# A change to a kernel

A Trainium2 kernel in Tile. Each change is traced through the code before it is run; then its result is given, and at the end why.

## The inputs

The reference program's inputs, by name, type and shape:

~~~text
x: float32 [6250, 64]
src: int32 [206250]
dst: int32 [206250]
edge_attr_64: float32 [206250, 64]
L0_gnn_W3: float32 [128, 64]
L0_gnn_b3: float32 [128]
L0_gnn_W4: float32 [64, 128]
L0_gnn_b4: float32 [64]
L2_gnn_mlp_w1: float32 [64, 64]
L2_gnn_mlp_b1: float32 [64]
L2_gnn_mlp_w2: float32 [64, 64]
L2_gnn_mlp_b2: float32 [64]
L2_gnn_Bw: float32 [64, 64]
L2_gnn_Bb: float32 [64]
L2_gnn_Cw: float32 [64, 64]
L2_gnn_Cb: float32 [64]
L2_gnn_pAw: float32 [64, 64]
L2_gnn_pAb: float32 [64]
L2_gnn_pBw: float32 [64, 64]
L2_gnn_pBb: float32 [64]
~~~

## The kernel

This version passes the check below. Parts that the changes do not touch are left out, as marked.

~~~python
from contextlib import ExitStack
import concourse.bass as bass
import concourse.tile as tile
from concourse import mybir
from concourse.masks import make_identity, make_lower_triangular
from concourse._compat import with_exitstack
F32 = mybir.dt.float32
BF16 = mybir.dt.bfloat16
FP16 = mybir.dt.float16
I32 = mybir.dt.int32
AF = mybir.ActivationFunctionType
OP = mybir.AluOpType
AX = mybir.AxisListType
P = 128
N = 6250
D = 64
NB = 49
NP = NB * P
CB = 7
NC = NB // CB
W = CB * P
E = 206250
J = 8
G = -(-E // (P * J))
# ... lines 25 to 27 left out
NT = 4
# ... lines 29 to 54 left out
):
    nc = tc.nc
    PSUM = bass.MemoryType.PSUM
    const = ctx.enter_context(tc.tile_pool(name="const", bufs=1))
    dram = ctx.enter_context(tc.tile_pool(name="dram", bufs=1, space=bass.MemoryType.DRAM))
# ... lines 60 to 63 left out
    sums = [dram.tile([NP + P, D], F32, name=f"sums{k}") for k in range(NT)]
    Vp_dram = dram.tile([NP, D], F32, name="Vp_dram")
    ident = const.tile([P, P], F32, name="ident")
    make_identity(nc, ident)
    earlier = const.tile([P, P], BF16, name="earlier")
    make_lower_triangular(nc, earlier, val=1.0, diag=False)
    lane = const.tile([P, P], BF16, name="lane")
    nc.gpsimd.iota(lane, pattern=[[1, P]], base=0, channel_multiplier=0,
                   allow_small_or_imprecise_dtypes=True)
    spare_line = const.tile([P, 1], I32, name="spare_line")
    nc.gpsimd.iota(spare_line, pattern=[[1, 1]], base=NA, channel_multiplier=1)
    spare_row = const.tile([P, 1], I32, name="spare_row")
    nc.gpsimd.iota(spare_row, pattern=[[1, 1]], base=NP, channel_multiplier=1)
# ... lines 77 to 80 left out
    X = const.tile([P, NB, D], F32, name="X")
# ... lines 82 to 102 left out
    W3_sb = const.tile([P, D], F32, name="W3_sb")
    nc.scalar.dma_start(W3_sb, W3)
    W4_sb = const.tile([D, P], F32, name="W4_sb")
# ... lines 106 to 112 left out
    BC = const.tile([P, 4 * D], F32, name="BC")
# ... lines 114 to 127 left out
    W3T = const.tile([D, P], F32, name="W3T")
    W4T = const.tile([P, D], F32, name="W4T")
    deg_dst = const.tile([P, NB], F32, name="deg_dst")
# ... lines 131 to 137 left out
    with ExitStack() as ph:
        zpool = ph.enter_context(tc.tile_pool(name="zpool", bufs=1))
        ipool = ph.enter_context(tc.tile_pool(name="ipool", bufs=1))
# ... lines 141 to 160 left out
        T = G * J
        s = src_i.rearrange("p g j -> p (g j)")
        d = dst_i.rearrange("p g j -> p (g j)")
        def ints(name):
            return ipool.tile([P, T], I32, name=name)
# ... lines 166 to 174 left out
        nc.vector.scalar_tensor_tensor(line, s_lo, float(NB), s_hi, op0=OP.mult, op1=OP.add)
        nc.vector.scalar_tensor_tensor(line, chunk, float(NP - 1), line, op0=OP.mult, op1=OP.add)
        nc.vector.scalar_tensor_tensor(line, line, float(CB), d_hi, op0=OP.mult, op1=OP.add)
# ... lines 178 to 182 left out
        digits = {}
        for name, v in (("s_hi", s_hi), ("s_lo", s_lo), ("d_hi", d_hi), ("d_lo", d_lo),
                        ("part", part)):
            digits[name] = ipool.tile([P, T], BF16, name=name + "_b")
# ... lines 187 to 195 left out
            row = bw.tile([P, P * J], I32, name="row")
# ... lines 197 to 201 left out
            before = bw.tile([P, J], I32, name="before")
# ... lines 203 to 227 left out
    node = ctx.enter_context(tc.tile_pool(name="node", bufs=1))
    stat = ctx.enter_context(tc.tile_pool(name="stat", bufs=2))
    def over_features(v, n=NB):
        return v.unsqueeze(2).to_broadcast([P, n, D])
# ... lines 232 to 235 left out
        nc.vector.tensor_scalar(t, deg, float(loops), 1.0, op0=OP.add, op1=OP.max)
# ... lines 237 to 243 left out
    norm0 = inverse_root(deg_dst, 1, "norm0")
    norm1 = inverse_root(deg_src, 0, "norm1")
    norm3 = inverse_root(deg_dst, 0, "norm3")
    def normed(scale=None):
        m = stat.tile([P, NB], F32, name="m")
        nc.vector.tensor_reduce(m, X, axis=AX.X, op=OP.add)
        nc.vector.tensor_scalar_mul(m, m, 1.0 / D)
        H = node.tile([P, NB, D], F32, name="H")
# ... lines 252 to 255 left out
        nc.vector.tensor_reduce(v, q, axis=AX.X, op=OP.add)
        nc.scalar.activation(v, v, AF.Sqrt, bias=eps, scale=1.0 / D)
        nc.vector.reciprocal(v, v)
        nc.vector.scalar_tensor_tensor(H, H, 0.0, over_features(v), op0=OP.max, op1=OP.mult)
# ... lines 260 to 264 left out
    def blocks(c):
        return slice(c * CB, (c + 1) * CB)
# ... lines 267 to 275 left out
        p = psum.tile([P, CB, D], F32, name="p_node")
# ... lines 277 to 287 left out
            p = psum.tile([D, 2, 512], F32, name="p_sum")
# ... lines 289 to 302 left out
            p = psum.tile([D, W], F32, name="p_sum")
# ... lines 304 to 321 left out
    with ExitStack() as ph:
        apool = ph.enter_context(tc.tile_pool(name="apool", bufs=3))
        wpool = ph.enter_context(tc.tile_pool(name="wpool", bufs=2))
        H, U = normed(norm0)
        U2 = node.tile([P, NB, D], F32, name="U", bufs=2)
        with tc.tile_pool(name="ps0", bufs=1, space=PSUM) as psum:
            def hidden(c, y):
                z = wpool.tile([P, CB, D], F32, name="z")
                nc.vector.tensor_add(z, y, U[:, blocks(c), :])
                nc.vector.tensor_mul(z, z, over_features(norm0[:, blocks(c)], CB))
                zT = to_features(wpool, psum, z, 0)
                h = wpool.tile([P, W], F32, name="h")
                p_h = psum.tile([P, W], F32, name="p_h")
                for lo, hi in PIECES:
                    nc.tensor.matmul(p_h[:, lo:hi], W3T, zT[:, lo:hi], start=True, stop=True)
                    nc.scalar.activation(h[:, lo:hi], p_h[:, lo:hi], AF.Relu, bias=b3_c)
                p_v = psum.tile([P, CB, D], F32, name="p_node")
                for k in range(CB):
                    nc.tensor.matmul(p_v[:, k, :], h[:, k * P:(k + 1) * P], W4T,
                                     start=True, stop=True)
                nc.vector.tensor_mul(U2[:, blocks(c), :], p_v,
                                     over_features(norm0[:, blocks(c)], CB))
# ... lines 344 to 351 left out
        H, U = normed(norm1)
        with tc.tile_pool(name="ps1", bufs=1, space=PSUM) as psum:
# ... lines 354 to 358 left out
        H, _ = normed()
        with tc.tile_pool(name="ps2", bufs=2, space=PSUM) as psum:
            for c in range(NC):
                hT = to_features(wpool, psum, H, c)
                aT = wpool.tile([D, W], F32, name="aT")
                for lo, hi in PIECES:
                    p_a = psum.tile([D, 512], F32, name="p_a")
# ... lines 366 to 376 left out
    with ExitStack() as ph:
        mpool = ph.enter_context(tc.tile_pool(name="mpool", bufs=3))
        ps_a = ph.enter_context(tc.tile_pool(name="ps_a", bufs=1, space=PSUM))
        ps_b = ph.enter_context(tc.tile_pool(name="ps_b", bufs=2, space=PSUM))
# ... lines 381 to 387 left out
        def messages(g, v):
# ... lines 389 to 406 left out
            p_bc = ps_b.tile([P, 2, 4, 2, D], F32, name="p_bc", bufs=1)
# ... lines 408 to 414 left out
            gate = mpool.tile([P, J, D], F32, name="gate")
# ... lines 416 to 428 left out
            before = mpool.tile([P, J], I32, name="before")
# ... lines 430 to 433 left out
            p_s = ps_b.tile([P, J, D], F32, name="p_s")
# ... lines 435 to 464 left out
    with ExitStack() as ph:
        apool = ph.enter_context(tc.tile_pool(name="apool", bufs=3))
        wpool = ph.enter_context(tc.tile_pool(name="wpool", bufs=2))
        psum = ph.enter_context(tc.tile_pool(name="ps3", bufs=2, space=PSUM))
        H, U = normed(norm3)
# ... lines 470 to 497 left out
NG = NP // 2
GC = -(-NG // P)
GB = 32
GQ = 2
CW = 448
CS = NP // CW
OF_CHUNK = ((0, 4), (4, CB))
SG = 8
# ... lines 506 to 508 left out
    per = N / E
# ... lines 510 to 517 left out
def fast(ctx, tc, bad, x, src, dst, edge_attr, W3, b3, W4, b4, w1, b1, w2, b2, Bw, Bb, Cw, Cb,
         pAw, pAb, pBw, pBb, out):
    nc = tc.nc
    PSUM = bass.MemoryType.PSUM
    const = ctx.enter_context(tc.tile_pool(name="const", bufs=1))
    dram = ctx.enter_context(tc.tile_pool(name="dram", bufs=1, space=bass.MemoryType.DRAM))
# ... lines 524 to 529 left out
    degs = dram.tile([GC * 2 * P], F32, name="degs")
    Vp_dram = dram.tile([NP, D], F32, name="Vp_dram")
    ident = const.tile([P, P], F32, name="ident")
    make_identity(nc, ident)
    ident_b = const.tile([P, P], BF16, name="ident_b")
    nc.vector.tensor_copy(ident_b, ident)
    twice = const.tile([P, D], F32, name="twice")
# ... lines 537 to 555 left out
    node = ctx.enter_context(tc.tile_pool(name="node", bufs=1, reuse_waits="tile"))
    stat = ctx.enter_context(tc.tile_pool(name="stat", bufs=2, reuse_waits="tile"))
    deg_dst = const.tile([P, NB], F32, name="deg_dst")
    missed = const.tile([P, 3], F32, name="missed")
    def blocks(c):
        return slice(c * CB, (c + 1) * CB)
    def over_features(v, n=CB):
        return v.unsqueeze(2).to_broadcast([P, n, D])
# ... lines 564 to 567 left out
        nc.vector.tensor_scalar(t, deg, float(loops), 1.0, op0=OP.add, op1=OP.max)
# ... lines 569 to 577 left out
        nc.vector.tensor_reduce(m, X_c, axis=AX.X, op=OP.add)
# ... lines 579 to 583 left out
        nc.vector.tensor_reduce(v, q, axis=AX.X, op=OP.add)
        nc.scalar.activation(v, v, AF.Sqrt, bias=eps, scale=1.0 / D)
        nc.vector.reciprocal(v, v)
        nc.vector.scalar_tensor_tensor(h, h, 0.0, over_features(v), op0=OP.max, op1=OP.mult)
    def of_nodes(pool):
        return pool.tile([P, NB, 3, D], BF16, name="U3")
    def split(u, U3, c):
        u3 = U3[:, blocks(c), :, :]
        nc.scalar.activation(u3[:, :, 0, :], u, AF.Copy)
        r = stat.tile([P, CB, D], F32, name="r")
        nc.vector.tensor_sub(r, u, u3[:, :, 0, :])
        nc.scalar.activation(u3[:, :, 1, :], r, AF.Copy)
        nc.vector.tensor_sub(u3[:, :, 2, :], r, u3[:, :, 1, :])
# ... lines 597 to 605 left out
            p = psum.tile([P, 512], F32, name="p_node")
# ... lines 607 to 611 left out
        p = psum.tile([P, 512], F32, name="p_node").rearrange("p (b f) -> p b f", f=D)
# ... lines 613 to 615 left out
    def spread(p, U3, b, at_block, w, first=0, n=NB):
# ... lines 617 to 621 left out
    X = node.tile([P, NB, D], F32, name="X")
    apart = ctx.enter_context(ExitStack())
    early = ExitStack()
    early_pool = early.enter_context(tc.tile_pool(name="early_pool", bufs=1, reuse_waits="tile"))
    def first_stage(ph):
        ipool = ph.enter_context(tc.tile_pool(name="ipool", bufs=1, reuse_waits="tile"))
        rpool = ph.enter_context(tc.tile_pool(name="rpool", bufs=3, reuse_waits="tile"))
        spool = ph.enter_context(tc.tile_pool(name="spool", bufs=3, side="right", reuse_waits="tile"))
        psum = ph.enter_context(tc.tile_pool(name="ps0", bufs=1, space=PSUM, reuse_waits="tile"))
# ... lines 631 to 634 left out
        with tc.tile_pool(name="dpool", bufs=1, reuse_waits="tile") as dpool:
# ... lines 636 to 641 left out
            nc.scalar.dma_start(X, x.rearrange("(b p) f -> p b f", p=P))
# ... lines 643 to 650 left out
            nc.vector.tensor_scalar(beyond, ident[:, P - 1:P], float(2 ** 16), None, op0=OP.mult)
            pads = dst_i[:, K1 - (EP - E):]
            nc.vector.tensor_scalar(pads, pads, beyond, None, op0=OP.add)
# ... lines 654 to 657 left out
            nc.vector.scalar_tensor_tensor(pair[:, :, 0], dst_i, float(NB), hi,
                                           op0=OP.mult, op1=OP.add)
            nc.vector.tensor_copy(pair[:, :, 1], src_i)
            nc.sync.dma_start(pairs[:EP, :].rearrange("(p k) t -> p k t", p=P), pair)
            nc.sync.dma_start(pairs[EP:, :].rearrange("(o e) t -> o (e t)", o=1), none)
        W3_sb = ipool.tile([P, P], F32, name="W3_sb")
        for k in range(2):
            nc.scalar.dma_start(W3_sb[:, k * D:(k + 1) * D], W3)
        W4_sb = ipool.tile([D, P], F32, name="W4_sb")
        nc.scalar.dma_start(W4_sb, W4)
        b3_c = column(b3, 1, "b3_c")
        b4_r = rows(b4, "b4_r")
        W3T = const.tile([P, P], F32, name="W3T")
        W4T = const.tile([P, D], F32, name="W4T")
# ... lines 672 to 677 stand in the diff
        turns = ipool.tile([P, 2 * NB, GQ], BF16, name="turns")
        nc.gpsimd.iota(turns, pattern=[[1, NB], [NB, 2], [0, GQ]], base=0, channel_multiplier=0,
                       allow_small_or_imprecise_dtypes=True)
        begin = ipool.tile([P, GC], F32, name="begin")
        begin_i = ipool.tile([P, GC], I32, name="begin_i")
        exact_i = ipool.tile([P, GC], I32, name="exact_i")
        junk = ipool.tile([P, P], F32, name="junk")
        key = ipool.tile([P, 2, GC * P], BF16, name="key")
        below = ipool.tile([P, 3, GC], F32, name="below")
        opool = ph.enter_context(tc.tile_pool(name="opool", bufs=2, reuse_waits="tile"))
        wpool = ph.enter_context(tc.tile_pool(name="wpool", bufs=1, reuse_waits="tile"))
        H0 = of_nodes(early_pool).rearrange("p b t f -> p (b t f)").bitcast(F32)[
            :, :NB * D].rearrange("p (b f) -> p b f", f=D)
        parts = {}
        def centred(c):
            h, X_c = H0[:, blocks(c), :], X[:, blocks(c), :]
            m = stat.tile([P, CB], F32, name="m")
            nc.vector.tensor_reduce(m, X_c, axis=AX.X, op=OP.add)
            nc.vector.tensor_scalar_mul(m, m, 1.0 / D)
            nc.vector.tensor_sub(h, X_c, over_features(m))
            parts["q", c] = stat.tile([P, CB, D], F32, name="q")
            nc.scalar.activation(parts["q", c], h, AF.Square)
        def deviation(c):
            v = parts["v", c] = stat.tile([P, CB], F32, name="v")
            nc.vector.tensor_reduce(v, parts.pop(("q", c)), axis=AX.X, op=OP.add)
            nc.scalar.activation(v, v, AF.Sqrt, bias=eps, scale=1.0 / D)
        def scaled(c):
            h, v = H0[:, blocks(c), :], parts.pop(("v", c))
            nc.vector.reciprocal(v, v)
            nc.vector.scalar_tensor_tensor(h, h, 0.0, over_features(v), op0=OP.max, op1=OP.mult)
        def scanned(c):
            w = min(max(int(c * 2 * P * E / N / LOOK) - 22, 0), NS - SW)
            nc.vector.tensor_scalar(junk, near[:, w:w + SW], start_of[:, c:c + 1],
                                    float(w - 1), op0=OP.is_lt, op1=OP.add,
# ... lines 712 to 716 left out
        def portions(s):
            lo, hi = OF_CHUNK[s % 2]
            return (hi - lo) * P // 2 // (2 * SG)
        strips = {}
        def one_hots(s, q, n):
            at = (s // 2 * W + OF_CHUNK[s % 2][0] * P) // 2 + q * 2 * SG
            lo = opool.tile([P, GB // GQ, 128, GQ], BF16, name="lo")
            hd = opool.tile([P, GB // GQ, 2 * NB, GQ], BF16, name="hd")
            for t, of, k in ((hd, turns, 0), (lo, count, 1)):
                t = t[:, :n * SG]
                nc.vector.tensor_tensor(
                    t, of.unsqueeze(1).to_broadcast(t.shape),
                    key[:, k, at:at + n * 2 * SG].rearrange("p (h j) -> p h j", j=GQ)
                    .unsqueeze(2).to_broadcast(t.shape),
                    op=OP.is_equal)
            return s, q, n, lo, hd
        def placed(s, q, n, lo, hd):
            if q == 0:
                strips[s] = new_strip()
            for r in range(2 * n):
                p = psum.tile([P, SG, P], F32, name="p_a", bufs=2)
                for j in range(SG):
                    g = r * SG + j
                    nc.tensor.matmul(p[:, j, :2 * NB], lo[:, g // GQ, :, g % GQ],
                                     hd[:, g // GQ, :, g % GQ], start=True, stop=True)
                col = 2 * (q * 2 + r) * SG
                nc.scalar.activation(
                    strips[s][:, :, col:col + 2 * SG].rearrange("p b (j l) -> p b j l", l=2),
                    p[:, :, :2 * NB].rearrange("p j (b l) -> p b j l", l=2), AF.Copy,
                    saturate=False)
                if r % 2:
                    if q + n == portions(s) and r == 2 * n - 1:
                        lo_, hi_ = OF_CHUNK[s % 2]
# ... lines 750 to 758 stand in the diff
        for c in range(NC + 2):
            norms += [(1.4, centred, c)] * (c < NC)
            norms += [(0.6, deviation, c - 1)] * (0 <= c - 1 < NC)
            norms += [(0.8, scaled, c - 2)] * (c >= 2)
        for _, f, *args in norms[:3]:
            f(*args)
        fill += norms[3:]
        for c in range(3):
            scanned(c)
        begun_at(0, 3)
        near_of, run_of, digits_of, credit, singles = {}, {}, {}, 0.0, 0
        for i in range(GC + 7):
            if i < GC:
                near_of[i] = rpool.tile([P, LOOK, 2], F32, name="near2")
                nc.gpsimd.indirect_dma_start(
                    out=near_of[i].rearrange("p e t -> p (e t)"), out_offset=None, in_=pairs[:, :],
                    in_offset=bass.IndirectOffsetOnAxis(ap=begin_i[:, i:i + 1], axis=0))
            if 0 <= i - 2 < GC:
                c = i - 2
                n = rpool.tile([P, 1], F32, name="n")
                nc.vector.tensor_scalar(junk[:, :LOOK], near_of.pop(c)[:, :, 0],
                                        start_of[:, c:c + 1], 0.0,
                                        op0=OP.is_lt, op1=OP.add, accum_out=n)
                nc.vector.tensor_add(exact_i[:, c:c + 1], begin[:, c:c + 1], n)
            if 0 <= i - 3 < GC:
                c = i - 3
                run_of[c] = rpool.tile([P, P, 2], F32, name="run")
# ... lines 786 to 806 stand in the diff
                    for k in range(3):
                        less = rpool.tile([P, 9 * P], BF16, name="less", bufs=2)
                        nc.vector.tensor_scalar(
                            less[:, :(c + 1 - c0) * P], key[:, 0, c0 * P:(c + 1) * P],
                            float(k * NB), None, op0=OP.is_lt)
                        for i_ in range(c0, c + 1):
                            nc.tensor.matmul(p[:, k * 9 + i_ - c0:k * 9 + i_ - c0 + 1],
                                             less[:, (i_ - c0) * P:(i_ - c0 + 1) * P],
                                             count[:, 1, 0:1], start=True, stop=True)
                    nc.vector.tensor_copy(
                        below[:, :, c0:c + 1],
                        p[:, :27].rearrange("p (k i) -> p k i", k=3)[:, :, :c + 1 - c0])
            credit += 1.4
            while credit > 0:
                cost, f, *args = fill.pop(0) if fill else (2.0, whole, 0, singles)
                singles += f is whole
                f(*args)
                credit -= cost
# ... lines 825 to 853 stand in the diff
        units = [(c, d0, min(2, hi - d0), (c * CB + d0 + min(2, hi - d0)) * P // 2 // (2 * SG),
                  2 * c + k)
                 for c in range(NC) for k, (lo, hi) in enumerate(OF_CHUNK)
                 for d0 in range(lo, hi, 2)]
        finished = []
        def convolve():
            for c, d0, m, upto, s in units:
                yield upto
                lo = OF_CHUNK[s % 2][0]
                if c not in zs:
                    zs[c] = wpool.tile([P, CB, D], F32, name="z", bufs=2) if c < NC - 1 else \
                        early_pool.tile([P, CB, D], F32, name="z")
                at = c * CB + d0
                p = psum.tile([P, 512], F32, name="p_sum", bufs=2)
                nc.tensor.matmul(p[:, :m * 3 * D], ident_b,
                                 U3[:, at:at + m, :, :].rearrange("p b t f -> p (b t f)"),
                                 start=True, stop=False)
                for b in range(NB):
                    for d in range(m):
                        nc.tensor.matmul(
                            p[:, d * 3 * D:(d + 1) * 3 * D],
                            strips[s][:, b, (d0 - lo + d) * P:(d0 - lo + d + 1) * P],
                            U3[:, b, :, :].rearrange("p t f -> p (t f)"),
# ... lines 877 to 888 stand in the diff
        def sums(n, built):
            while n > 0 and state["upto"] <= built:
                state["upto"] = next(steps, 10 ** 9)
                state["done"] += 1
                n -= 1
        def hidden(c, wpool, psum):
            z = zs[c]
            nc.vector.tensor_mul(z, z, over_features(norm0[:, blocks(c)]))
            yield
            p_t = psum.tile([P, 512], F32, name="p_node")
            for k in range(4):
                b = min(2 * k, CB - 2)
                nc.tensor.transpose(p_t[:, k * P:(k + 1) * P],
                                    z[:, b:b + 2, :].rearrange("p b f -> p (b f)"), ident)
            zT = wpool.tile([P, 512], F32, name="feat")
            nc.scalar.activation(zT, p_t, AF.Copy)
            yield
            h = wpool.tile([P, 2, 512], F32, name="h")
            for k in range(2):
                p_h = psum.tile([P, 512], F32, name="p_node")
                nc.tensor.matmul(p_h, W3T[k * D:(k + 1) * D, :], zT[k * D:(k + 1) * D, :],
                                 start=True, stop=True)
                nc.scalar.activation(h[:, k, :], p_h, AF.Relu, bias=b3_c)
                yield
            p_v = psum.tile([P, 512], F32, name="p_node").rearrange("p (b f) -> p b f", f=D)
            for b in range(CB):
                k, q = (b % 2, b // 2) if b < CB - 1 else (1, 3)
                nc.tensor.matmul(p_v[:, b, :], h[:, k, q * P:(q + 1) * P], W4T,
# ... lines 917 to 951 stand in the diff
        assert state["upto"] == 10 ** 9 and built == NP // 2 // (2 * SG)
        return norm0, norm3, V3, b4_r, hidden
    with ExitStack() as ph, tc.manual_schedule(
            engines={ET.PE, ET.DVE, ET.Activation, ET.Pool}):
        norm0, norm3, V3, b4_r, hidden = first_stage(ph)
    def normed_and_split(h, U3, c, scale):
        normed(h, X[:, blocks(c), :])
        u = stat.tile([P, CB, D], F32, name="u")
        nc.vector.tensor_mul(u, h, over_features(scale[:, blocks(c)]))
        split(u, U3, c)
    def gather(apool, wpool, psum, U3, then, beside=iter(())):
        zeros = wpool.tile([P, 6 * D], BF16, name="zeros", bufs=1)
        nc.vector.memset(zeros, 0.0)
        for c in range(NC):
            p = [psum.tile([P, 512], F32, name=f"p_acc{q}") for q in range(4)]
            for k in range(NC):
                t = apool.tile([P, CB, W], COUNT, name="piece")
                nc.sync.dma_start(t, A[c][:, blocks(k), :])
                for d in range(CB):
                    if k == 0 and d % 2 == 0:
                        nc.tensor.matmul(p[d // 2][:, :6 * D], ident_b, zeros,
                                         start=True, stop=False)
                    for b in range(CB):
                        nc.tensor.matmul(
                            p[d // 2][:, d % 2 * 3 * D:(d % 2 + 1) * 3 * D],
                            t[:, b, d * P:(d + 1) * P],
                            U3[:, k * CB + b, :, :].rearrange("p t f -> p (t f)"),
                            start=False, stop=(k == NC - 1 and b == CB - 1 and d in (1, 3, 5, 6)))
                for _ in range(2 - (c > 0 or k > 4)):
                    next(beside, None)
            z = wpool.tile([P, CB, D], F32, name="zg")
            for q in range(4):
                n = min(2, CB - 2 * q)
                nc.vector.tensor_reduce(
                    z[:, 2 * q:2 * q + n, :],
                    p[q][:, :n * 3 * D].rearrange("p (d t f) -> p d f t", t=3, f=D),
                    axis=AX.X, op=OP.add)
            then(c, z)
    def prepared(psum):
        cpool = apart.enter_context(tc.tile_pool(name="cpool", bufs=1, side="right", reuse_waits="tile"))
        before = ExitStack()
        tpool = before.enter_context(tc.tile_pool(name="tpool", bufs=1, side="right", reuse_waits="tile"))
# ... lines 994 to 997 left out
        BC = cpool.tile([P, 4 * D], F32, name="BC")
# ... lines 999 to 1002 left out
        bias = tpool.tile([1, 4, 2, D], F32, name="bias")
# ... lines 1004 to 1010 left out
        GH = G // 2
# ... lines 1012 to 1015 left out
        def row(i):
            rows_i.append(tpool.tile([GH, P, J], I32, name="rows_i", bufs=2))
# ... lines 1018 to 1020 left out
        for _ in range(6):
            yield
        for i in range(4):
# ... lines 1024 to 1027 left out
            yield
            for j0 in range(0, J, 4):
                p = psum.tile([P, 4, GH], F32, name="p_turn", bufs=2)
                for j in range(4):
                    nc.tensor.transpose(p[:, j, :], rows_f[:, j0 + j, :], ident[:GH, :GH])
                nc.vector.tensor_copy(halves_of[i][1][:, :, j0:j0 + 4],
                                      p.rearrange("p j g -> p g j"))
                yield
        nc.vector.tensor_copy(bias3[0], bias)
        nc.vector.tensor_sub(rest, bias, bias3[0])
# ... lines 1038 to 1040 left out
        BC_b = cpool.tile([3, 8 * D], BF16, name="BC_b")
        for k in range(3):
            nc.gpsimd.dma_start(BC_b[k:k + 1, :], bias3[k].rearrange("o a b f -> o (a b f)"))
        ones = cpool.tile([3, P], BF16, name="ones")
        nc.vector.memset(ones, 1.0)
        yield
        origin = tpool.tile([P, G], F32, name="origin")
        g0 = 0
        for g in range(1, G + 1):
            if g == G or window(g) != window(g0):
                nc.gpsimd.memset(origin[:, g0:g], float(window(g0) * QN))
                g0 = g
        rel = tpool.tile([P, G, J], F32, name="rel")
        nc.vector.tensor_tensor(rel, dst_g, origin.unsqueeze(2).to_broadcast([P, G, J]),
                                op=OP.subtract)
        yield
        off = tpool.tile([P, G, J], F32, name="off")
        nc.vector.tensor_scalar(off, rel, float(P), None, op0=OP.is_ge)
        nc.vector.tensor_scalar(rel, rel, 0.0, None, op0=OP.is_lt)
        nc.vector.tensor_add(off, off, rel)
        nc.vector.tensor_reduce(missed[:, 1:2], off.rearrange("p g j -> p (g j)"), axis=AX.X,
# ... lines 1062 to 1076 stand in the diff
                     BC, BC_b, ones, src_g, lane, own, count))
    made = []
    with ExitStack() as ph:
        wpool = ph.enter_context(tc.tile_pool(name="wpool", bufs=2, reuse_waits="tile"))
        values = []
        with tc.tile_pool(name="apool", bufs=7, reuse_waits="tile") as apool, \
                tc.tile_pool(name="ps1", bufs=1, space=PSUM, reuse_waits="tile") as psum:
            def convolved(c, z):
                add_whole(z, V3, c)
                nc.vector.tensor_mul(z, z, over_features(norm0[:, blocks(c)]))
                nc.vector.tensor_add(z, z, over_blocks(b4_r, CB))
                nc.vector.tensor_add(X[:, blocks(c), :], X[:, blocks(c), :], z)
                h = wpool.tile([P, CB, D], F32, name="h")
                if c == 0:
                    values.append(of_nodes(node))
                normed_and_split(h, values[0], c, norm3)
            with tc.manual_schedule(engines={ET.PE, ET.DVE}):
                gather(apool, wpool, psum, V3, convolved, (
                    step for steps in (hidden(NC - 1, wpool, psum), prepared(psum))
                    for step in steps))
        U3 = values[0]
# ... lines 1098 to 1101 left out
        with tc.tile_pool(name="apool", bufs=8, reuse_waits="tile") as apool, \
                tc.tile_pool(name="ps2", bufs=1, space=PSUM, reuse_waits="tile") as psum:
            def turned(c, z):
                nc.vector.tensor_mul(z, z, over_features(norm3[:, blocks(c)]))
                nc.vector.tensor_add(X[:, blocks(c), :], X[:, blocks(c), :], z)
                h = wpool.tile([P, CB, D], F32, name="h")
                normed(h, X[:, blocks(c), :])
                p_h = psum.tile([P, 512], F32, name="p_node")
                for k in range(4):
                    b = min(2 * k, CB - 2)
                    nc.tensor.transpose(p_h[:, k * P:(k + 1) * P],
                                        h[:, b:b + 2, :].rearrange("p b f -> p (b f)"), ident)
                hT = wpool.tile([P, 512], F32, name="hT")
                nc.scalar.activation(hT, p_h, AF.Copy)
                p_a = psum.tile([P, 512], F32, name="p_a")
# ... lines 1117 to 1133 left out
    H = late.tile([P, NB, D], F32, name="H")
    U3 = of_nodes(node)
# ... lines 1136 to 1138 left out
    with ExitStack() as ph:
        cpool, w1_d, w2_d, b1_c, b2_c, BC, BC_b, ones, src_g, lane, own, count = made.pop()
        mpool = ph.enter_context(tc.tile_pool(name="mpool", bufs=3, reuse_waits="tile"))
        ps_a = ph.enter_context(tc.tile_pool(name="ps_a", bufs=1, space=PSUM, reuse_waits="tile"))
# ... lines 1143 to 1172 left out
            p = ps_a.tile([P, 4, P], F32, name="p_sum", bufs=2)
# ... lines 1174 to 1184 left out
        def partial(i, s):
            t = held["here", i, s // 2]
            p = ps_a.tile([P, 512], F32, name="p_sum", bufs=2)
# ... lines 1188 to 1190 left out
            def added():
                if i == 0:
                    nc.vector.tensor_copy(Y[:, s, :], p[:, :CW])
                else:
                    nc.vector.tensor_add(Y[:, s, :], Y[:, s, :], p[:, :CW])
# ... lines 1196 to 1221 left out
        def finished(c):
# ... lines 1223 to 1228 left out
            normed_and_split(H[:, blocks(c), :], U3, c, norm3)
            if c < NC - 1:
# ... lines 1231 to 1234 left out
        last = {b: g for g in range(G) for b, _, _ in halves(g)}
        ends = [last[c * CB + CB - 1] for c in range(NC)]
        BC_AT, M_AT, SUM_AT, ADD_AT = 3, 4, 5, 6
        of = [{} for _ in range(G)]
        ends = [e + ADD_AT for e in ends]
        def loaded(g):
            of[g]["e"] = mpool.tile([P, J * D], F32, name="e", bufs=6)
            nc.sync.dma_start(of[g]["e"], edge_attr[g * P * J:(g + 1) * P * J, :].rearrange(
                "(p j) f -> p (j f)", j=J))
        def fetched(g):
            v = of[g]["v"] = mpool.tile([P, J, D], F32, name="v", bufs=4)
            for j in range(J):
                nc.gpsimd.indirect_dma_start(
                    out=v[:, j, :], out_offset=None, in_=Vp_dram[:, :],
                    in_offset=bass.IndirectOffsetOnAxis(ap=src_g[:, g, j:j + 1], axis=0))
        def turned_edges(g):
            p = of[g]["p_e"] = ps_a.tile([P, 512], F32, name="p_e")
            e = of[g].pop("e")
            for k in range(J // 2):
                nc.tensor.transpose(p[:, k * P:(k + 1) * P], e[:, k * P:(k + 1) * P], ident)
        def layer(g, w, x, p):
            of[g][p] = ps_a.tile([P, 512], F32, name=p)
            nc.tensor.matmul(of[g][p], w, of[g].pop(x), start=True, stop=True)
        def evicted(g, p, t, **how):
            of[g][t] = mpool.tile([P, 512], F32, name=t)
            nc.scalar.activation(of[g][t], of[g].pop(p), **how)
        def gates_and_shifts(g):
            p_bc = of[g]["p_bc"] = ps_a.tile([P, J, 2, D], F32, name="p_bc")
            h2 = of[g].pop("h2")
            for b in range(2):
                nc.tensor.matmul(p_bc[:, 4 * b:4 * b + 4].rearrange("p j o f -> p (j o f)"), ones,
                                 BC_b, start=True, stop=False)
                for k in range(2):
                    q = 2 * b + k
# ... lines 1269 to 1300 stand in the diff
                if b in begun:
                    nc.vector.scalar_tensor_tensor(H[:, b, :], r, part, H[:, b, :],
                                                   op0=OP.mult, op1=OP.add)
                else:
                    nc.vector.tensor_scalar(H[:, b, :], r, part, None, op0=OP.mult)
                    begun.add(b)
            return [b // CB for b, _, _ in halves(g) if last[b] == g and b % CB == CB - 1]
        def slot(i):
            def at(later):
                return 0 <= i - later < G
            if i + 4 < G:
                loaded(i + 4)
            if at(3):
                evicted(i - 3, "p_2", "h2", func=AF.Relu, bias=b2_c)
            if at(M_AT):
                gated(i - M_AT)
                clipped(i - M_AT)
            if at(0):
                fetched(i)
                turned_edges(i)
# ... lines 1321 to 1335 stand in the diff
            if at(BC_AT):
                gates_and_shifts(i - BC_AT)
            if at(0):
                evicted(i, "p_e", "eT", func=AF.Copy)
# ... lines 1340 to 1346 stand in the diff
                summed(i - SUM_AT)
            for c in done:
                finished(c)
        for g in range(4):
            loaded(g)
        with tc.manual_schedule(engines={ET.PE, ET.Activation, ET.DVE}):
            for i in range(G + ADD_AT):
                slot(i)
            read_them()
        assert not todo and len(crossings) == 28 * 2 * CB
        nc.vector.tensor_reduce(missed[:, 2:3], unlike, axis=AX.X, op=OP.add)
        ones_c = cpool.tile([P, P], F32, name="ones_c")
        nc.vector.memset(ones_c, 1.0)
        p_m = ps_a.tile([P, 512], F32, name="p_e")
        nc.tensor.matmul(p_m[:, :3], ones_c, missed, start=True, stop=True)
        of_all = cpool.tile([P, 3], F32, name="of_all")
        nc.vector.tensor_scalar(of_all[:, 0:1], p_m[:, 0:1], float(E), None, op0=OP.not_equal)
        nc.vector.tensor_copy(of_all[:, 1:3], p_m[:, 1:3])
# ... lines 1365 to 1368 left out
    with ExitStack() as ph:
        apool = ph.enter_context(tc.tile_pool(name="apool", bufs=6, reuse_waits="tile"))
        wpool = ph.enter_context(tc.tile_pool(name="wpool", bufs=2, reuse_waits="tile"))
        psum = ph.enter_context(tc.tile_pool(name="ps4", bufs=1, space=PSUM, reuse_waits="tile"))
        upool = ph.enter_context(tc.tile_pool(name="upool", bufs=1, reuse_waits="tile"))
        for layer in range(3):
            V3 = of_nodes((upool, node)[layer]) if layer < 2 else None
            def propagated(c, y):
                z = wpool.tile([P, CB, D], F32, name="z")
                s3 = over_features(norm3[:, blocks(c)])
                nc.vector.tensor_mul(z, y, s3)
                if V3 is not None:
                    u = wpool.tile([P, CB, D], F32, name="u")
                    nc.vector.tensor_mul(u, z, s3)
                    split(u, V3, c)
                h = H[:, blocks(c), :]
                nc.vector.tensor_add(h, h, z)
                if V3 is None:
# ... lines 1387 to 1403 left out
                    p = psum.tile([P, 512], F32, name="p_sum", bufs=2)
# ... lines 1405 to 1410 left out
            U3 = V3
def gnn_kernel(tc, *args):
    nc = tc.nc
    with tc.tile_pool(name="verdict", bufs=1) as verdict:
# ... lines 1415 to 1424 left out
def kernel(**inputs):
# ... lines 1426 to 1430 left out
    for name in _INS:
# ... lines 1432 to 1436 left out
        args.append(nc.dram_tensor(f"in_{name}", a.shape, mybir.dt.from_np(a.dtype),
                                   kind="ExternalInput").ap())
    args.append(nc.dram_tensor("out_0", (N, D), F32, kind="ExternalOutput").ap())
# ... lines 1440 to 1443 left out
~~~

## The check

Each version is built for the chip and then run in the instruction-level simulator with its race detector on. The run must end, and the outputs must be finite and agree with the reference within bounds. A version can fail by a data race, a semaphore race, a deadlock, NaN or inf, wrong values, a read of memory that it has not written, or a refusal by the build. The simulator fills memory that was never written with NaN and refuses most reads of bytes that still belong to an earlier tile. Tile gives a tile its slot at its first write; tiles of one tag take their slots in the order in which the code first writes them, while other ready work may be reordered; a deadlock over slots is found when the kernel is built.

## Change 1, to the kernel above

~~~diff
--- before.py
+++ after.py
@@ -672,6 +672,13 @@
         start_of = ipool.tile([P, GC], F32, name="start_of")
         nc.gpsimd.iota(start_of, pattern=[[2 * NB * P, GC]], base=0, channel_multiplier=2 * NB,
                        allow_small_or_imprecise_dtypes=True)
+        minus = ipool.tile([P, GC], F32, name="minus")
+        nc.gpsimd.iota(minus, pattern=[[-2 * NB * P, GC]], base=0, channel_multiplier=-2 * NB,
+                       allow_small_or_imprecise_dtypes=True)
+        spread_2 = ipool.tile([P, 2, P], F32, name="spread_2")
+        nc.gpsimd.memset(spread_2, 0.0)
+        for k in range(2):
+            nc.gpsimd.tensor_copy(spread_2[:, k, k::2], twice)
         count = ipool.tile([P, 128, GQ], BF16, name="count")
         nc.gpsimd.iota(count, pattern=[[1, 128], [0, GQ]], base=0, channel_multiplier=0,
                        allow_small_or_imprecise_dtypes=True)
@@ -750,9 +757,13 @@
                         nc.sync.dma_start(strip_of(s, slice(0, NB)),
                                           strips[s][:, :, :(hi_ - lo_) * P])
                     yield
+        waiting = []
+        def place():
+            while waiting:
+                for _ in placed(*waiting.pop(0)):
+                    pass
         def whole(s, q):
-            for _ in placed(*one_hots(s, q, 1)):
-                pass
+            waiting.append(one_hots(s, q, 1))
         fill = [(0.4, scanned, c) for c in range(3, 10)] + [(0.3, begun_at, 3, 10)]
         fill += [(0.4, scanned, c) for c in range(10, GC)] + [(0.3, begun_at, 10, GC)]
         norms = []
@@ -786,21 +797,24 @@
                 nc.gpsimd.indirect_dma_start(
                     out=run_of[c].rearrange("p e t -> p (e t)"), out_offset=None, in_=pairs[:, :],
                     in_offset=bass.IndirectOffsetOnAxis(ap=exact_i[:, c:c + 1], axis=0))
+            if 0 <= i - 6 < GC:
+                c = i - 6
+                nc.scalar.activation(key[:, :, c * P:(c + 1) * P],
+                                     digits_of.pop(c)[:, :2 * P].rearrange("p (k s) -> p k s", k=2),
+                                     AF.Copy)
             if 0 <= i - 5 < GC:
                 c = i - 5
                 run = run_of.pop(c)
-                digits = digits_of[c] = rpool.tile([P, 2, P], BF16, name="digits")
-                nc.vector.tensor_scalar(digits[:, 0, :], run[:, :, 0], start_of[:, c:c + 1], None,
-                                        op0=OP.subtract)
+                digits = rpool.tile([P, 2, P], BF16, name="digits")
+                nc.scalar.activation(digits[:, 0, :], run[:, :, 0], AF.Identity,
+                                     bias=minus[:, c:c + 1])
                 nc.scalar.activation(digits[:, 1, :], run[:, :, 1], AF.Copy)
+                p = digits_of[c] = psum.tile([P, 1024], BF16, name="p_dig")
+                for k in range(2):
+                    nc.tensor.transpose(p[:, k * P:(k + 1) * P], digits[:, k, :], ident_b)
+            place()
             if 0 <= i - 6 < GC:
                 c = i - 6
-                p = psum.tile([P, 1024], BF16, name="p_dig")
-                digits = digits_of.pop(c)
-                for k in range(2):
-                    nc.tensor.transpose(p[:, k * P:(k + 1) * P], digits[:, k, :], ident_b)
-                nc.vector.tensor_copy(key[:, :, c * P:(c + 1) * P],
-                                      p[:, :2 * P].rearrange("p (k s) -> p k s", k=2))
                 if c % 9 == 8 or c == GC - 1:
                     c0 = c // 9 * 9
                     p = psum.tile([P, 512], F32, name="p_node")
@@ -825,29 +839,18 @@
         assert singles <= portions(0) and not fill
         deg = ipool.tile([P, 2, GC], F32, name="deg")
         nc.vector.tensor_sub(deg, below[:, 1:, :], below[:, :2, :])
-        nc.vector.tensor_reduce(missed[:, 0:1], deg.rearrange("p l c -> p (l c)"), axis=AX.X,
-                                op=OP.add)
-        by_col = ipool.tile([GC, P, 2], F32, name="by_col")
         p = psum.tile([P, 512], F32, name="p_node")
-        for k in range(2):
-            nc.tensor.transpose(p[:GC, k * P:(k + 1) * P], deg[:, k, :], ident)
-        nc.vector.tensor_copy(by_col, p[:GC, :2 * P].rearrange("c (l p) -> c p l", l=2))
-        nc.sync.dma_start(degs.rearrange("(c e) -> c e", c=GC),
-                          by_col.rearrange("c p l -> c (p l)"))
-        by_block = ipool.tile([NB, P], F32, name="by_block")
-        nc.sync.dma_start(by_block, degs[:NP].rearrange("(b p) -> b p", p=P))
+        for h in range(2):
+            for k in range(2):
+                nc.tensor.matmul(p[:, h * GC:(h + 1) * GC], spread_2[h * D:(h + 1) * D, k, :],
+                                 deg[h * D:(h + 1) * D, k, :], start=(k == 0), stop=(k == 1))
         jobs = [(s, q) for s in range(CS) for q in range(portions(s))][singles:]
-        for _ in range(2 + len(jobs) % 2):
+        place()
+        if len(jobs) % 2:
             whole(*jobs.pop(0))
-        p = psum.tile([P, SG, P], F32, name="p_a", bufs=2)
-        nc.tensor.transpose(p[:, 0, :], W3_sb, ident)
-        nc.vector.tensor_copy(W3T, p[:, 0, :])
-        p = psum.tile([P, SG, P], F32, name="p_a", bufs=2)
-        nc.tensor.transpose(p[:, 0, :D], W4_sb, ident[:D, :D])
-        nc.vector.tensor_copy(W4T, p[:, 0, :D])
-        p = psum.tile([P, 512], F32, name="p_node")
-        nc.tensor.transpose(p[:, :NB], by_block, ident[:NB, :NB])
-        nc.vector.tensor_copy(deg_dst, p[:, :NB])
+        for h in range(2):
+            n = (NB + 1 - h) // 2
+            nc.vector.tensor_copy(deg_dst[:, h::2], p[:, h * GC:h * GC + n])
         norm0 = inverse_root(deg_dst, 1, "norm0")
         U3 = of_nodes(node)
         zs = {}
@@ -877,12 +880,17 @@
                             start=False, stop=(b == NB - 1 and d == m - 1))
                         if (b, d) != (NB - 1, m - 1):
                             yield upto
+                owed.append((c, d0, m, p))
+        owed = []
+        def added():
+            for c, d0, m, p in owed:
                 nc.vector.tensor_reduce(
                     zs[c][:, d0:d0 + m, :],
                     p[:, :m * 3 * D].rearrange("p (d t f) -> p d f t", t=3, f=D),
                     axis=AX.X, op=OP.add)
                 if d0 + m == CB:
                     finished.append(c)
+            owed.clear()
         steps = convolve()
         state = {"upto": next(steps), "done": 0}
         total = NB * NB
@@ -917,35 +925,66 @@
                                  start=True, stop=True)
                 if b == CB // 2:
                     yield
+            yield
             nc.vector.tensor_mul(z, p_v[:, :CB, :], over_features(norm0[:, blocks(c)]))
+            nc.scalar.activation(V3[:, blocks(c), 0, :], z, AF.Copy)
             yield
-            split(z, V3, c)
-        built = portions(0) * CS // 2 + portions(1) * CS // 2 - len(jobs)
+            r = stat.tile([P, CB, D], F32, name="r")
+            nc.vector.tensor_sub(r, z, V3[:, blocks(c), 0, :])
+            nc.scalar.activation(V3[:, blocks(c), 1, :], r, AF.Copy)
+            yield
+            nc.vector.tensor_sub(V3[:, blocks(c), 2, :], r, V3[:, blocks(c), 1, :])
+        built = portions(0) * CS // 2 + portions(1) * CS // 2 - len(jobs) - len(waiting)
+        us = {}
+        for c in range(NC + 2):
+            if c < NC:
+                us[c] = wpool.tile([P, CB, D], F32, name="z", bufs=2)
+                nc.vector.tensor_mul(us[c], H0[:, blocks(c), :], over_features(norm0[:, blocks(c)]))
+                nc.scalar.activation(U3[:, blocks(c), 0, :], us[c], AF.Copy)
+            if 0 <= c - 1 < NC:
+                r = us["r", c - 1] = stat.tile([P, CB, D], F32, name="r")
+                nc.vector.tensor_sub(r, us.pop(c - 1), U3[:, blocks(c - 1), 0, :])
+                nc.scalar.activation(U3[:, blocks(c - 1), 1, :], r, AF.Copy)
+            if c >= 2:
+                nc.vector.tensor_sub(U3[:, blocks(c - 2), 2, :], us.pop(("r", c - 2)),
+                                     U3[:, blocks(c - 2), 1, :])
+                if c == 2 and waiting:
+                    place()
+                    built += 1
+                sums(2 * CB, built)
         ready = one_hots(*jobs[0], 2)
-        for c in range(NC):
-            u = wpool.tile([P, CB, D], F32, name="z", bufs=2)
-            nc.vector.tensor_mul(u, H0[:, blocks(c), :], over_features(norm0[:, blocks(c)]))
-            split(u, U3, c)
-            sums(2 * CB, built)
+        nc.vector.tensor_reduce(missed[:, 0:1], deg.rearrange("p l c -> p (l c)"), axis=AX.X,
+                                op=OP.add)
+        p = psum.tile([P, SG, P], F32, name="p_a", bufs=2)
+        nc.tensor.transpose(p[:, 0, :], W3_sb, ident)
+        nc.vector.tensor_copy(W3T, p[:, 0, :])
+        p = psum.tile([P, SG, P], F32, name="p_a", bufs=2)
+        nc.tensor.transpose(p[:, 0, :D], W4_sb, ident[:D, :D])
+        nc.vector.tensor_copy(W4T, p[:, 0, :D])
         V3 = of_nodes(early_pool)
         norm3 = inverse_root(deg_dst, 0, "norm3")
         layers, at = [], 0
+        def layer_step():
+            while finished and finished[0] < NC - 1:
+                layers.append(hidden(finished.pop(0), wpool, psum))
+            if layers and next(layers[0], "end") == "end":
+                layers.pop(0)
         for k in range(0, len(jobs), 2):
             coming = one_hots(*jobs[k + 2], 2) if k + 2 < len(jobs) else None
             for _ in placed(*ready):
-                built += 1
+                added()
                 at += 1
                 left = max(len(jobs) + 5 - at, 1)
                 sums(-(-(total - state["done"]) // left), built)
-                while finished and finished[0] < NC - 1:
-                    layers.append(hidden(finished.pop(0), wpool, psum))
-                if at % 3 == 0 and layers and next(layers[0], "end") == "end":
-                    layers.pop(0)
+                built += 1
+                if at % 2 == 0:
+                    layer_step()
             ready = coming
         while state["done"] < total:
+            added()
             sums(14, built)
-            if layers and next(layers[0], "end") == "end":
-                layers.pop(0)
+            layer_step()
+        added()
         for steps_ in layers:
             for _ in steps_:
                 pass
@@ -1062,15 +1101,15 @@
                                 op=OP.add)
         yield
         nc.vector.tensor_scalar(dst_g, dst_g, P - 1, None, op0=OP.bitwise_and)
-        lane = cpool.tile([P, G, J], BF16, name="lane")
+        lane = cpool.tile([P, G, J], F32, name="lane")
         nc.vector.tensor_copy(lane, dst_g)
         own = cpool.tile([P, P // QN, 2], F32, name="own")
         nc.vector.memset(own[:, :, 0], 0.0)
         for q in range(P // QN):
             nc.vector.memset(own[q * QN:(q + 1) * QN, :q + 1, 0], 1.0)
         nc.vector.tensor_scalar(own[:, :, 1], own[:, :, 0], -1.0, 1.0, op0=OP.mult, op1=OP.add)
-        count = cpool.tile([P, P, J], BF16, name="count")
-        nc.gpsimd.iota(count, pattern=[[1, P], [0, J]], base=0, channel_multiplier=0,
+        count = cpool.tile([P, P], BF16, name="count")
+        nc.gpsimd.iota(count, pattern=[[1, P]], base=0, channel_multiplier=0,
                        allow_small_or_imprecise_dtypes=True)
         before.close()
         made.append((cpool, w1_d, w2_d, b1_c, b2_c,
@@ -1269,32 +1308,38 @@
                     nc.tensor.matmul(p_bc[:, 2 * q:2 * q + 2].rearrange("p j o f -> p (j o f)"),
                                      h2[:, q * P:(q + 1) * P], BC, start=False, stop=(k == 1))
         def gated(g):
-            gate = of[g]["gate"] = mpool.tile([P, J, D], F32, name="gate")
-            nc.scalar.activation(gate, of[g]["p_bc"][:, :, 0, :], AF.Sigmoid)
+            gate = of[g]["p_bc"][:, :, 0, :]
+            nc.scalar.activation(gate, gate, AF.Sigmoid)
         def clipped(g):
             m = of[g]["m"] = mpool.tile([P, J, D], F32, name="m")
-            nc.vector.tensor_mul(m, of[g].pop("gate"), of[g].pop("v"))
-            nc.vector.tensor_add(m, m, of[g].pop("p_bc")[:, :, 1, :])
+            p_bc = of[g].pop("p_bc")
+            nc.vector.tensor_mul(m, p_bc[:, :, 0, :], of[g].pop("v"))
+            nc.vector.tensor_add(m, m, p_bc[:, :, 1, :])
             nc.vector.tensor_scalar_max(m, m, EPS)
         def squared(g):
-            m = of[g]["m"]
+            m = of[g].pop("m")
             m3 = of[g]["m3"] = mpool.tile([P, J, 3, D], BF16, name="m3")
+            p_m = of[g]["p_m"] = ps_a.tile([P, 512], F32, name="p_sum", bufs=2).rearrange(
+                "p (j f) -> p j f", f=D)
             nc.scalar.activation(m3[:, :, 0, :], m, AF.Square)
-            nc.scalar.activation(m, m, AF.Square)
+            nc.scalar.activation(p_m, m, AF.Square)
         def compared_nodes(g):
-            to = of[g]["to"] = mpool.tile([P, P, J], BF16, name="to")
-            nc.vector.tensor_tensor(
-                to, count, lane[:, g, :].unsqueeze(1).to_broadcast([P, P, J]), op=OP.is_equal)
+            to = of[g]["to"] = mpool.tile([P, J, P], BF16, name="to")
+            for j in range(J):
+                nc.vector.tensor_scalar(to[:, j, :], count, lane[:, g, j:j + 1], None,
+                                        op0=OP.is_equal)
         def summed(g):
-            p = of[g]["p_s"] = ps_a.tile([P, 512], F32, name="p_s")[:, :3 * D]
+            of[g]["p_s"] = ps_a.tile([P, 512], F32, name="p_s")
+            p = of[g]["p_s"][:, :3 * D]
             m3, to = of[g].pop("m3"), of[g].pop("to")
             for j in range(J):
-                nc.tensor.matmul(p, to[:, :, j], m3[:, j].rearrange("p t f -> p (t f)"),
+                nc.tensor.matmul(p, to[:, j, :], m3[:, j].rearrange("p t f -> p (t f)"),
                                  start=(j == 0), stop=(j == J - 1))
         begun = set()
         def added_to_nodes(g):
-            r = mpool.tile([P, D], F32, name="r_s")
-            nc.vector.tensor_reduce(r, of[g].pop("p_s").rearrange("p (t f) -> p f t", f=D),
+            p = of[g].pop("p_s")
+            r = p[:, 3 * D:4 * D]
+            nc.vector.tensor_reduce(r, p[:, :3 * D].rearrange("p (t f) -> p f t", f=D),
                                     axis=AX.X, op=OP.add)
             for k, (b, q0, q1) in enumerate(halves(g)):
                 part = own[:, q1 if k else q0, k:k + 1]
@@ -1321,15 +1366,14 @@
             read_them()
             if at(1):
                 layer(i - 1, w1_d, "eT", "p_1")
-            if at(M_AT):
-                squared(i - M_AT)
             n = -(-len(todo) // max(min(k for k in ends if k >= i) + 1 - i, 1))
             some_of(n - n // 2)
             if at(M_AT):
+                squared(i - M_AT)
                 compared_nodes(i - M_AT)
-                m, m3 = of[i - M_AT].pop("m"), of[i - M_AT]["m3"]
-                nc.vector.tensor_sub(m, m, m3[:, :, 0, :])
-                nc.scalar.activation(m3[:, :, 1, :], m, AF.Copy)
+                p_m, m3 = of[i - M_AT].pop("p_m"), of[i - M_AT]["m3"]
+                nc.vector.tensor_sub(p_m, p_m, m3[:, :, 0, :])
+                nc.scalar.activation(m3[:, :, 1, :], p_m, AF.Copy)
             done = added_to_nodes(i - ADD_AT) if at(ADD_AT) else []
             if at(2):
                 layer(i - 2, w2_d, "h1", "p_2")
@@ -1340,7 +1384,7 @@
             if at(1):
                 evicted(i - 1, "p_1", "h1", func=AF.Relu, bias=b1_c)
             if at(M_AT):
-                nc.vector.tensor_sub(m3[:, :, 2, :], m, m3[:, :, 1, :])
+                nc.vector.tensor_sub(m3[:, :, 2, :], p_m, m3[:, :, 1, :])
             read_them()
             some_of(n // 2)
             if at(SUM_AT):
~~~

### Trace

1. Hunks in order.
- 672: new `minus` (F32 iota, negated `start_of`) and `spread_2` [P, 2, P], filled from `twice` on GpSimd.
- 757: `whole` queues its one-hots in `waiting`; `place()` drains them.
- 797: the `p_dig` transposes move to step i-5; the copy to `key` moves to ScalarE at i-6; the subtract becomes Identity with bias.
- 839: the DRAM round trip of `deg` becomes four matmuls into one `p_node` tile, then two strided copies.
- 880: the `p_sum` reduce is deferred through `owed` and `added`.
- 925: splits are pipelined; weight transposes and `missed[:, 0:1]` move later; `built += 1` follows `sums`.
- 1101: `lane` F32, `count` [P, P].
- 1308 to 1384: sigmoid in place in `p_bc`; `p_m` under tag `p_sum`; `r` inside `p_s`; `to` becomes [P, J, P].

2. Constants. NG = 3136, GC = 25, CS = 14. `portions(0)` = 4·128/2/16 = 16, `portions(1)` = 12, 196 in all.

3. `minus`. Column c, partition p holds -(12544c + 98p), at most 313502 in size, exact in fp32. Identity with scale 1 and that bias gives `run - start_of`. GpSimd writes `spread_2` in SBUF only, and the memset covers the columns the copies skip. The fill of `twice` is left out. If partition q holds a one at column q mod 64, then `spread_2[q, k, 2m+k]` selects m = q mod 64.

4. `p_dig` has one slot. At i = 5 the transposes write it for c = 0. At i = 6 the ScalarE copy of c = 0 is written first, the transposes for c = 1 after it. At i = 30 the copy of c = 24 runs. The reader always precedes the next writer, so one slot suffices. The `less` compare follows the `key` copy in the same trip.

5. `waiting` in the first loop. One trip adds 1.4 credit and `whole` costs 2.0, so at most one entry is queued before the next `place()`. Tags `lo` and `hd` have two slots, which is ample. The last leftover is drained by `place()` after `jobs` is formed.

6. The `deg` matmuls, values. The old path put `deg[p, l, c]` at node 256c + 2p + l, so block 2c + p//64 and partition 2(p mod 64) + l. The new path gives output partition 2m + k, column h·25 + c, from `deg[64h + m, k, c]`. The copies take n = 25 for h = 0 and n = 24 for h = 1, which fill blocks 0 to 48. The mapping agrees. The flags also hold: group h = 0 has both matmuls issued before the `start=True` of h = 1 clears the bits, and clearing keeps the data.

7. The `deg` matmuls, banks. For h = 0 the operands are `spread_2[0:64, k, :]` and `deg[0:64, k, :]`; for h = 1 they are partitions 64 to 127. The Trainium skill, "TensorE: Matmul & The Clock Gate", says the row tile follows the operands' start partition and that matmuls in distinct row groups run concurrently. So h = 0 is row tile 0 and h = 1 is row tile 64. Both write the one tile `p = psum.tile([P, 512], F32, name="p_node")`, 2 KiB per partition, one bank. Columns are 0 to 24 and 25 to 49, on all 128 partitions, so all four quadrants are shared. Does anything separate matmul (h=0, k=1) from matmul (h=1, k=0)? They are neighbours on TensorE, and no other engine touches `p` between them. Their columns are disjoint, so no data dependence joins them, and Tile gives two TensorE instructions queue order only. The Trainium skill, "PSUM — Partial Sum Buffer", says different row tiles may not access one bank at once, that software must synchronise them, and that such a pair raises the collision error at four or more fp32 columns. Here each has 25. By contrast, `hidden` takes a new `p_h` for each k, with a ScalarE read between the two row tiles. This pair is an unordered bank conflict, and it is issued on every run.

8. `built`. If `len(jobs)` is odd, one job is queued, `built` excludes it, and at c == 2 `place()` runs before `built += 1`. `ready = one_hots(*jobs[0], 2)` then takes the other slot. In the main loop `sums` now sees `built` one lower, which is the cautious side. After the last yield `built` reaches 196, as the assert wants.

9. The U3 pipeline. Trip c = 2 completes chunk 0 (blocks 0 to 6). `sums(14, built)` then issues the identity matmul on blocks 0 and 1 and 14 matmuls on `strips[s]`, b = 0 to 6 at m = 2. Trip 8 completes chunk 6 and issues b = 42 to 48: 98 matmuls, and the generator runs on, appends to `owed`, and stops at the next `yield upto`. No read runs ahead of its write. Tag `z` has two slots: `us[c]` is last read in trip c+1, before `us[c+2]` is written. Tag `r` behaves alike, since `r[c-2]` is read in trip c and `r[c]` is written in trip c+1.

10. `owed` against two `p_sum` slots. A unit takes 98 steps, or 49 at m = 1. One `sums` call issues about 2401/185, some 13 or 14 steps, and `added()` precedes each call. At most one finished unit is owed while the next fills the second slot. `zs[c]` is first written in `added()`, after all `us` tiles are read. Whether `hidden(c)` ends before `zs[c+2]` needs its slot: `hidden` has nine yields, one step per two placements, about 20 placements, while a chunk takes 343 steps, about 25 placements. That leaves a full chunk of slack. `W3T` and `W4T` are written before the first `layer_step`. The trailing `added()` serves the last unit.

11. Edge stage. `lane` values are below 128, and an F32 pointer scalar is legal against a BF16 `count`. ScalarE writes fp32 into `p_bc`, which is a permitted PSUM write. Each VectorE instruction in `clipped` has one PSUM tensor input, and so has `tensor_sub(p_m, p_m, m3[:, :, 0, :])`. The next `p_bc` group opens with `start=True` per bank.

12. `r = p[:, 3 * D:4 * D]` is columns 192 to 255, written by the reduce before it is read, disjoint from the reduce's input. `added_to_nodes(i - 6)` pops `p_s`, which `summed((i - 1) - 5)` wrote in the previous slot, before the next `summed`. `p_m` joins an existing tag, so the bank count does not grow. Its other users, `crossed` and `partial`, run through `read_them` and `some_of`, which are left out, so the slot rotation there is not traced.

13. Weighing. Steps 3 to 6 and 8 to 12 close on printed lines, apart from the untraced `p_sum` users, where a build deadlock is possible but not shown. Step 7 stands on printed lines alone: two row tiles write one bank back to back with nothing between them. It lies early, in the first stage. The forecast is a PSUM bank conflict reported as a race; a refusal of the same pair at build time is the lesser alternative.

Verdict before the run: it fails with a data race (chance of passing: 17 in 100).

### Result

The version failed with a data race.

~~~text
PsumBankConflict: PSUM bank conflict (core 0): PE WRITE(p_node_1055) and the earlier PE WRITE(p_node_1055) both use PSUM bank 1, partitions 0-31, and nothing orders them: the earlier instruction is PE instruction #540 and engine PE is only synchronized with PE instructions through #538. PSUM collision: two Tensor Engine matmuls from different row tiles (stationary operands at SBUF partitions 0 and 64, tiling mode 64x128) write the same PSUM bank quadrant (partitions 0-127 and 0-127) without ordering. The PE array runs different row tiles of one tiling mode concurrently; on trn2 this is NRT error 1004 (PSUM_COLLISION) at 4 or more fp32 columns per matmul and silently wrong sums at 1-2 columns.
Prior Instruction I-1057 :  PE Matmult out=[dt.float32@p_node_1055_set:[[512, 128], [1, 25]]] in=[dt.float32@deg_1053_set+25:[[50, 64], [1, 25]], dt.float32@spread_2_154_set+128:[[256, 64], [1, 128]]] start_tensor_calc=False stop_tensor_calc=True tile_size=(64, 128) tile_position=(0, 0) 
Current Instruction I-1058 :  PE Matmult out=[dt.float32@p_node_1055_set+25:[[512, 128], [1, 25]]] in=[dt.float32@deg_1053_set+3200:[[50, 64], [1, 25]], dt.float32@spread_2_154_set+16384:[[256, 64], [1, 128]]] start_tensor_calc=True stop_tensor_calc=False tile_size=(64, 128) tile_position=(64, 0) 
~~~

## Trying a fix

Step 7 found it: I-1057 is matmul (h=0, k=1) at tile_position (0, 0), I-1058 is (h=1, k=0) at (64, 0), both in p_node_1055, bank 1, columns 0 and 25 onward. The repair must order the halves; evacuating between them does so with the one `p_node` slot.

~~~diff
--- before.py
+++ after.py
@@ -840,16 +840,15 @@
         deg = ipool.tile([P, 2, GC], F32, name="deg")
         nc.vector.tensor_sub(deg, below[:, 1:, :], below[:, :2, :])
-        p = psum.tile([P, 512], F32, name="p_node")
         for h in range(2):
+            p = psum.tile([P, 512], F32, name="p_node")
             for k in range(2):
-                nc.tensor.matmul(p[:, h * GC:(h + 1) * GC], spread_2[h * D:(h + 1) * D, k, :],
+                nc.tensor.matmul(p[:, :GC], spread_2[h * D:(h + 1) * D, k, :],
                                  deg[h * D:(h + 1) * D, k, :], start=(k == 0), stop=(k == 1))
+            n = (NB + 1 - h) // 2
+            nc.vector.tensor_copy(deg_dst[:, h::2], p[:, :n])
         jobs = [(s, q) for s in range(CS) for q in range(portions(s))][singles:]
         place()
         if len(jobs) % 2:
             whole(*jobs.pop(0))
-        for h in range(2):
-            n = (NB + 1 - h) // 2
-            nc.vector.tensor_copy(deg_dst[:, h::2], p[:, h * GC:h * GC + n])
         norm0 = inverse_root(deg_dst, 1, "norm0")
         U3 = of_nodes(node)
~~~

Each half now has its own `p_node` tile. The pool has one slot, so the second half's first matmul waits for the VectorE copy, which waits for the first half's matmuls. The copies still take 25 and 24 columns, and no PSUM bank is added. VectorE meets no later work before these copies, so no cycle arises. What remains is a later fault that the first one hid, such as in the edge stage's untraced `p_sum` users or in the left-out fill of `twice`. Chance of passing: 82 in 100.

The patched version passed the check.

The run confirms that ordering the halves removes the conflict and that no later fault shows in the simulator; the patched version was not run on a chip. It cures the fault and keeps both row tiles, but gives up issuing the four matmuls back to back. "The pool has one slot" is false: `p_a` has `bufs=2`; the tag `p_node` has one. "The repair must order the halves" is too strong, since one row tile would also do.

## Why change 1 failed

The rule that decides the case is that of the Trainium skill, "PSUM — Partial Sum Buffer": different row tiles may not access one bank at once, and software must order them. Before the change, `deg` went through two transposes over all 128 partitions, so these lines used no second row tile.

A chip would be harmed too: the skill gives error 1004 at four or more fp32 columns, and these matmuls have 25 (not run).

The trace in hindsight. Step 7 decided it, and its pair and its 25 columns hold. Some statements elsewhere are wrong, and none touches the verdict. Step 10 gives `hidden` nine yields, but the printed lines hold eight, so nine calls of `next` end it and the estimate of about 20 placements stands. Its "`added()` precedes each call" is false for the calls `sums(2 * CB, built)` in the `us` loop. Those seven calls issue at most 98 steps, so they finish at most one unit, and `added()` runs before the next call. Its "full chunk of slack" is also too much: `zs[c+2]` is first written one chunk and one unit of 98 steps after `zs[c]` is finished, about 33 placements by the step's own rate, so about 13 remain after `hidden(c)`. Step 11 gives each VectorE instruction in `clipped` one PSUM input, but `tensor_scalar_max(m, m, EPS)` has none, which keeps within the limit of one.

Steps 3 and 6 rested on the left-out fill of `twice`. Step 10 rested on estimated placement rates. Step 13 is therefore wrong to say that steps 3 to 6 and 8 to 12 close on printed lines apart from the `p_sum` users. Step 12 left the other `p_sum` users untraced.

Neither a refusal nor the slot deadlock of step 13 occurred. The patched version differs from the failing one only in the `deg` matmuls and their copies, and its pass settles those doubts in the simulator. It leaves the two row tiles in `hidden` as they were, where the ScalarE read of `p_h` falls between them. The trace named no second fault.

To carry over. When a change slices matmul operands at different start partitions, such as 0 and 64, check whether matmuls from those row tiles write the same quadrant of one PSUM bank with no wait between them. Disjoint columns of one bank do not separate them.
